# A change to a kernel

A Trainium2 kernel in Tile for eight cores. Each change is traced through the code before it is run; then its result is given, and at the end why.

## The inputs

From the reference program:

~~~python
kernel_name = 'mk_decoder_postln_d1_seqx_r4_de9041'
~~~

The reference program's inputs, by name, type and shape, before any split over the cores:

~~~text
x: bfloat16 [64, 128, 256]
ctx_1024: bfloat16 [64, 128, 256]
L0_attn_Wq: bfloat16 [256, 1024]
L0_attn_bq: bfloat16 [1024]
L0_attn_Wk: bfloat16 [256, 1024]
L0_attn_Wv: bfloat16 [256, 1024]
L0_attn_Wproj: bfloat16 [1024, 256]
L0_attn_bproj: bfloat16 [256]
L0_attn_Wr: bfloat16 [256, 160]
L0_attn_br: bfloat16 [160]
L0_attn_b_nd: bfloat16 [10, 256]
L0_xattn_Wq: bfloat16 [256, 256]
L0_xattn_Wk: bfloat16 [256, 256]
L0_xattn_Wv: bfloat16 [256, 256]
L0_xattn_Wo: bfloat16 [256, 256]
L0_ffn_w_gate: bfloat16 [8, 256]
L0_ffn_w_fc: bfloat16 [8, 128, 256]
L0_ffn_w_proj: bfloat16 [8, 256, 128]
~~~

## The kernel

This version passes the check below.

~~~python
from types import SimpleNamespace as NS
import numpy as np
from concourse import bass, mybir
from concourse.bass_isa import ReduceOp
from concourse.libnrt import (
    PhysicalAddress,
    get_dma_mask_from_physical,
    logical_to_physical_core_id,
)
BF = mybir.dt.bfloat16
F32 = mybir.dt.float32
I32 = mybir.dt.int32
U32 = mybir.dt.uint32
ALU = mybir.AluOpType
ACTF = mybir.ActivationFunctionType
AX = mybir.AxisListType
NB = 8
CHUNKS = ((0, 2), (2, 2), (4, 2), (6, 1), (7, 1))
UNITS = ((0, 2), (2, 2), (4, 2), (6, 2))
SCHED = """
br/0/ rr.0/0/ br/1/ rr.0/2/ rr.0/1/ qp.0.2/0/ rr.0/3/ qp.0.3/0/ qp.0.2/1/ kp.0.2/0/ qp.0.3/1/ kp.0.3/0/
kp.0.2/1/s kp.0.7/0/ kp.0.3/1/v qp.0.4/0/ kp.0.7/1/s kp.0.5/0/ qp.0.4/1/ qp.0.5/0/ kp.0.5/1/s kp.0.0/0/
qp.0.5/1/ kp.0.1/0/ kp.0.0/1/v mr.0/0/ qp.0.0/0/ kp.0.1/1/v qp.1.4/0/ qp.0.0/1/ qp.0.1/0/ qp.1.4/1/ kp.0.6/0/
qp.0.1/1/ v.3.0/0/ kp.0.6/1/s qp.0.7/0/ v.3.0/1/v kp.1.6/0/ qp.0.7/1/ rr.1/0/ kp.1.6/1/v rr.1/2/ v.0.0/0/
rr.1/1/ v.1.1/0/ v.0.0/1/s rr.1/3/ v.0.1/0/ v.1.1/1/v qp.0.6/0/ v.0.1/1/v lr.1.0/0/ qp.0.6/1/ kp.0.4/0/
lr.0.0/0/ kp.0.4/1/s l1.0.0/0/ l1.1.0/0/ l1.0.0/1/ v2.1/0/ qp.1.5/0/ v2.1/1/v l1.1.0/1/ v.1.0/0/ l1.0.0/2/
lr.2.1/0/ v.1.0/1/v qp.1.5/1/ qp.1.1/0/ l1.1.0/2/ v.3.1/0/ qp.1.1/1/ a1.0.0/0/ rs.6/0/ a1.0.0/1/ v.3.1/1/s
lr.1.1/0/ a1.0.0/2/ rs.3/0/ l1.1.1/0/ l1.2.1/0/ rs.0/0/ l1.1.1/1/ v.2.0/0/ rs.1/0/ kp.1.3/0/ v.2.0/1/v l1.2.1/1/
l1.1.1/2/ qp.1.0/0/ kp.1.3/1/v lr.0.1/0/ qp.1.0/1/ l1.2.1/2/ a1.1.0/0/ a1.1.0/1/ a1.1.1/0/ a1.1.1/1/ a1.1.0/2/
lr.3.0/0/ rs.5/0/ l1.0.1/0/ a1.1.1/2/ l1.3.0/0/ rs.2/0/ l1.0.1/1/ k2.0.0/0/ rs.7/0/ qp.1.7/0/ k2.0.0/1/v
l1.3.0/1/ l1.0.1/2/ qp.1.3/0/ kp.1.2/0/ qp.1.7/1/ l1.3.0/2/ t1.1/0/ qp.1.3/1/ t1.1/2/ lr.2.0/0/ kp.1.2/1/s
t1.1/3/v rs.4/0/ a1.0.1/0/ t1.1/1/ a1.0.1/1/ lr.3.1/0/ a1.0.1/2/ j1.1/0/ t1.0/0/ j1.1/1/ t1.0/2/ t1.0/1/
l1.2.0/0/ l1.3.1/0/ t1.0/3/s j1.1/2/ a1.3.0/0/ a1.3.0/1/ l1.2.0/1/ kp.1.1/0/ j1.1/3/ a1.3.0/2/ j1.0/0/ l1.3.1/1/
l1.2.0/2/ j1.1/4/ kp.1.0/0/ kp.1.1/1/s j1.0/1/ l1.3.1/2/ v.6.0/0/ kp.1.0/1/s qp.1.2/0/ j1.0/2/ v.6.0/1/v j1.0/3/
v.4.0/0/ qp.1.2/1/ k2.0.1/0/ j1.0/4/ v.4.0/1/v v.2.1/0/ k2.0.1/1/s a1.2.0/0/ a1.2.0/1/ v.2.1/1/s x1.0/0/
lr.6.0/0/ a1.2.0/2/ x1.0/1/s v2.0/0/ q2.0/0/ v2.0/1/v qp.1.6/0/ q2.0/1/ a1.3.1/0/ a1.3.1/1/ l1.6.0/0/ qp.1.6/1/
a1.3.1/2/ l2.0.0/0/ l1.6.0/1/ x1.1/0/ v.5.0/0/ x1.1/1/v t1.3/0/ l2.0.0/1/ v.5.0/1/v t1.3/2/ l1.6.0/2/ v2.3/0/
lr.4.0/0/ t1.3/3/v t1.3/1/ l2.0.0/2/ q2.1/0/ v2.3/1/s l2.0.1/0/ q2.1/1/ l1.4.0/0/ a1.2.1/0/ l2.0.1/1/ a1.2.1/1/
j1.3/0/ a1.2.1/2/ l1.4.0/1/ l2.0.1/2/ kp.1.5/0/ j1.3/1/ kp.1.4/0/ kp.1.5/1/s l1.4.0/2/ t1.2/0/ j1.3/2/ t1.2/2/
kp.1.4/1/v t1.2/1/ l2.1.1/0/ j1.3/3/ l2.1.0/0/ t1.2/3/s a1.6.0/0/ a1.6.0/1/ j1.3/4/ a2.0/0/ l2.1.1/1/ a1.6.0/2/
j1.2/0/ l2.1.0/1/ a2.0/1/ l2.1.1/2/ v.4.1/0/ j1.2/1/ t2.0/0/ kp.1.7/0/ v.4.1/1/s l2.1.0/2/ t2.0/1/v a1.4.0/0/
j1.2/2/ a1.4.0/1/ lr.4.1/0/ kp.1.7/1/v j1.2/3/ sf/0/ lr.5.1/0/ a1.4.0/2/ l1.4.1/0/ j1.2/4/ l1.5.1/0/ l1.4.1/1/
x1.3/0/ sf/1/ a2.1/0/ x1.3/1/v j2.0/0/ l1.5.1/1/ a2.1/1/ q2.3/0/ l1.4.1/2/ lr.5.0/0/ j2.0/1/ x1.2/0/ q2.3/1/
l1.5.0/0/ l1.5.1/2/ t2.1/0/ x1.2/1/v a1.4.1/0/ j2.0/2/ l1.5.0/1/ a1.4.1/1/ v2.2/0/ t2.1/1/v a1.4.1/2/ lr.6.1/0/
j2.0/3/ v2.2/1/s q2.2/0/ l1.5.0/2/ j2.1/0/ j2.0/4/ q2.2/1/ t1.4/0/ j2.1/1/ t1.4/2/ l1.6.1/0/ t1.4/1/ a1.5.0/0/
t1.4/3/v l1.6.1/1/ a1.5.0/1/ v.5.1/0/ j2.1/2/ fz/0/ a1.5.0/2/ j2.1/3/ v.6.1/0/ v.5.1/1/s l1.6.1/2/ l2.2.1/0/
j2.1/4/ l2.2.0/0/ v.6.1/1/v l2.2.1/1/ a1.5.1/0/ a1.5.1/1/ j1.4/0/ a1.5.1/2/ l2.2.0/1/ l2.2.1/2/ mx.0/0/ mx.0/2/
j1.4/1/ v.7.1/0/ mx.0/1/s mx.0/3/s l2.2.0/2/ t1.5/0/ v.7.1/1/v t1.5/2/ t1.5/1/ mr.0/1/ l2.3.0/0/ j1.4/2/
t1.5/3/s l2.3.1/0/ mr.0/2/ j1.4/3/ a1.6.1/0/ l2.3.0/1/ a1.6.1/1/ j1.5/0/ j1.4/4/ a1.6.1/2/ mr.0/3/ l2.3.1/1/
l2.3.0/2/ fc.0.2/0/ mr.0/4/ lr.7.1/0/ fc.0.2/1/ l2.3.1/2/ fc.0.0/0/ j1.5/1/ lr.7.0/0/ mg.0/0/ j1.5/2/ a2.3/0/
mr.1/0/ fc.0.0/1/ mg.0/1/v t1.6/0/ j1.5/3/ a2.3/1/ t1.6/2/ mg.0/2/ t1.6/1/ a2.2/0/ j1.5/4/ fc.0.1/0/ t1.6/3/s
a2.2/1/ t2.3/0/ fc.0.3/0/ fc.0.1/1/ t2.3/1/v j2.3/0/ fc.0.3/1/ t2.2/0/ l1.7.1/0/ j2.3/1/ t2.2/1/s x1.5/0/
mg.0/3/ l1.7.1/1/ x1.4/0/ j2.2/0/ x1.5/1/v j1.6/0/ j2.3/2/ x1.4/1/v j2.3/3/ j2.2/1/ k2.1.0/0/ j2.3/4/ q2.5/0/
j2.2/2/ k2.1.0/1/s k2.1.1/0/ j1.6/1/ l1.7.1/2/ q2.5/1/ l1.7.0/0/ k2.1.1/1/v v2.5/0/ l1.7.0/1/ j2.2/3/ v.7.0/0/
j1.6/2/ j2.2/4/ l2.5.1/0/ j1.6/3/ v2.5/1/s hg.0.0/0/ yr.0/0/ v.7.0/1/s hg.0.3/0/ l1.7.0/2/ mx.1/0/ mx.1/2/
j1.6/4/ l2.5.1/1/ y.0.0/0/ mx.1/3/v hg.0.2/0/ q2.4/0/ a1.7.0/0/ hg.0.1/0/ mx.1/1/s a1.7.0/1/ l2.5.0/0/ l2.5.1/2/
q2.4/1/ a1.7.0/2/ mr.1/1/ y.0.1/0/ l2.5.0/1/ mr.1/2/ a1.7.1/0/ a1.7.1/1/ y.0.2/0/ a1.7.1/2/ v2.4/0/ l2.5.0/2/
mr.1/3/ l2.4.1/0/ v2.4/1/s y.0.3/0/ mr.1/4/ l2.4.1/1/ x1.6/0/ t1.7/0/ t1.7/2/ x1.6/1/s mo.0/0/ l2.4.1/2/
l2.4.0/0/ t1.7/1/ a2.5/0/ l2.4.0/1/ q2.6/0/ t1.7/3/v mo.0/1/ v2.6/0/ a2.5/1/ j1.7/0/ q2.6/1/ l2.4.0/2/ mo.0/2/
v2.6/1/s t2.5/0/ mo.0/3/ l2.6.1/0/ j1.7/1/ a2.4/0/ t2.5/1/s
|
send 0
|
l2.6.1/1/ l2.6.0/0/ j1.7/2/ mg.1/0/ a2.4/1/ j1.7/3/ fc.1.0/0/ l2.6.0/1/ mg.1/1/v l2.6.1/2/ t2.4/0/ j1.7/4/
j2.5/0/ t2.4/1/v mg.1/2/ fc.1.0/1/ x1.7/0/ j2.5/1/ j2.4/0/ l2.6.0/2/ x1.7/1/v fc.1.2/0/ j2.5/2/ j2.4/1/ mr.2/0/
q2.7/0/ fc.1.2/1/ a2.6/0/ j2.5/3/ q2.7/1/ fc.1.1/0/ j2.4/2/ j2.5/4/ j2.4/3/ fc.1.3/0/ a2.6/1/ mg.1/3/ fc.1.1/1/
l2.7.0/0/ j2.4/4/ fc.1.3/1/ t2.6/0/ mx.2/0/ l2.7.0/1/ mx.2/2/ t2.6/1/v v2.7/0/ mx.2/1/v mx.2/3/v v2.7/1/v
mr.2/1/ j2.6/0/ mr.2/2/ l2.7.1/0/ j2.6/1/ mr.2/3/ l2.7.1/1/ yr.1/0/ l2.7.0/2/ mr.2/4/ l2.7.1/2/ hg.1.1/0/
mg.2/0/ fc.2.3/0/ hg.1.0/0/ mg.2/1/s hg.1.3/0/ mr.3/0/ mg.2/2/ a2.7/0/ j2.6/2/ fc.2.3/1/ y.1.0/0/ hg.1.2/0/
j2.6/3/ a2.7/1/ y.1.1/0/ j2.6/4/ t2.7/0/ yr.2/0/ gd/0/ fc.2.2/0/ t2.7/1/s j2.7/0/ mg.2/3/ fc.2.2/1/ y.1.2/0/
j2.7/1/ y.1.3/0/ fc.2.1/0/ j2.7/2/ mo.1/0/ gd/1/ j2.7/3/ fc.2.0/0/ fc.2.1/1/ fc.2.0/1/ j2.7/4/ mo.1/1/ gd/2/
mx.3/0/ mx.3/2/ mx.3/1/v mx.3/3/s mo.1/2/ fc.3.0/0/ hg.2.1/0/ mo.1/3/ mr.3/1/ hg.2.0/0/ fc.3.1/0/ fc.3.0/1/
|
send 1
|
mr.3/2/ y.2.0/0/ fc.3.1/1/ hg.2.2/0/ y.2.1/0/ mr.3/3/ hg.2.3/0/ y.2.2/0/ mr.3/4/ y.2.3/0/ mo.2/0/ mg.3/0/
fc.3.3/0/ mg.3/1/s hg.3.0/0/ fc.3.3/1/ fc.3.2/0/ mo.2/1/ hg.3.0/1/ hg.3.1/0/ fc.3.2/1/ yr.3/0/ mo.2/2/ y.3.0/0/
hg.3.1/1/ hg.3.2/0/ mo.2/3/ hg.3.3/0/ hg.3.2/1/
|
send 2
|
y.3.1/0/ hg.3.3/1/ y.3.2/0/ y.3.3/0/ mo.3/0/ mo.3/1/ mo.3/2/ mo.3/3/
|
send 3
|
send 4
|
flag
"""
def input_shard_spec():
    ax = ("core_a", "core_b", "hbm")
    return {"x": (ax, None, None), "ctx_1024": (ax, None, None)}
def _rank0_route(arm):
    me = arm.logical % 8
    par = arm.node_id_4 & 1
    src = logical_to_physical_core_id(arm.logical, par, trn_type="TRN2")
    assert src == arm.pa.phys, (src, arm.pa.phys)
    dst = logical_to_physical_core_id(arm.logical - me, par, trn_type="TRN2")
    return me, PhysicalAddress.from_phys(dst), get_dma_mask_from_physical(src, dst)
class K:
    def __init__(self, tc, ins, outs):
        full = lambda h: h[(slice(None),) * len(h.shape)]
        self.tc, self.nc = tc, tc.nc
        self.ins = {k: full(v) for k, v in ins.items()}
        self.out = full(outs[0])
        self.alt = 0
    def evac(self, out, in_, eng):
        nc = self.nc
        if eng == "s":
            nc.scalar.copy(out=out, in_=in_)
        else:
            nc.vector.tensor_copy(out, in_)
    def mm(self, out, lhsT, rhs, start, stop):
        self.nc.tensor.matmul(out, lhsT=lhsT, rhs=rhs, start=start, stop=stop, skip_group_check=True)
    def ps(self, shape, dt=F32):
        return self.psmm.tile(shape, dt, name="mm", tag="mm")
    def tr4(self, dst, srcs, eng="v"):
        c = NS()
        def pe():
            blocks = srcs()
            c.p = self.ps([128, len(blocks), 128], BF)
            for i, s in enumerate(blocks):
                self.nc.tensor.transpose(c.p[:, i, :], s, self.ident[:])
        return [pe, lambda e=eng: self.evac(dst(), c.p[:], e)]
    def go(self, chunks):
        for f in chunks:
            f()
    def setup(self):
        nc, ins, C = self.nc, self.ins, self.const
        x, ctx = ins["x"], ins["ctx_1024"]
        par = (np.arange(128) // 16) % 2
        cst = np.zeros((128, 10), np.float32)
        cst[:, 0:8] = np.arange(8)[None, :]
        cst[:, 8] = par == 0
        cst[:, 9] = par == 1
        cdr = nc.inline_tensor(cst, name="cst_tab")
        self.cst = C.tile([128, 10], F32, name="cst")
        self.xs = C.tile([128, NB, 256], BF, name="xs", tag="wD")
        wr = C.tile([128, 2, 160], BF, name="wr")
        wq = C.tile([128, 2, 1024], BF, name="wq", tag="wA")
        wk = C.tile([128, 2, 1024], BF, name="wk", tag="wB")
        wv = C.tile([128, 2, 1024], BF, name="wv", tag="wC")
        self.wproj = C.tile([128, 8, 256], BF, name="wproj")
        wg_r = C.tile([128, 256], BF, name="wg_r")
        bq_r = C.tile([128, 128], BF, name="bq_r")
        brb = C.tile([128, 160], BF, name="brb")
        bpb = C.tile([128, 256], BF, name="bpb")
        bnd = C.tile([128, 128], BF, name="bnd")
        self.mhalf = C.tile([128, 8], F32, name="mhalf")
        nc.vector.memset(self.mhalf[:], -0.5)
        warm = C.tile([128, 512], BF, name="warm", tag="wR")
        nc.vector.memset(warm[:].bitcast(F32), 0.0)
        act0 = C.tile([128, 1], F32, name="act0")
        nc.scalar.activation(act0[:], self.mhalf[:, 0:1], ACTF.Exp)
        wqv = ins["L0_attn_Wq"].rearrange("(k p) n -> p k n", p=128)
        wkv = ins["L0_attn_Wk"].rearrange("(k p) n -> p k n", p=128)
        self.xT = C.tile([128, 2, NB, 128], BF, name="xT")
        def load_xT(h):
            nc.sync.dma_start_transpose(out=self.xT[:, :, h * 4:h * 4 + 4, :].rearrange("p k b t -> p k (b t)"),
                                        in_=x[h * 4:h * 4 + 4].rearrange("b t e -> (b t) e"))
        load_xT(0)
        nc.scalar.dma_start(out=wr[:], in_=ins["L0_attn_Wr"].rearrange("(k p) n -> p k n", p=128))
        nc.scalar.dma_start(out=brb[:], in_=ins["L0_attn_br"].partition_broadcast(128))
        nc.gpsimd.dma_start(out=bnd[0:10, :], in_=ins["L0_attn_b_nd"][:, 0:128])
        nc.gpsimd.dma_start(out=bq_r[0:8, :], in_=ins["L0_attn_bq"].rearrange("(m p) -> m p", p=128))
        for h in range(2):
            cols = slice(h * 512, h * 512 + 512)
            nc.sync.dma_start(out=wq[:, :, cols], in_=wqv[:, :, cols])
            nc.sync.dma_start(out=wk[:, :, cols], in_=wkv[:, :, cols])
        self.load_xT = load_xT
        self.ident = C.tile([128, 128], BF, name="ident")
        rev = C.tile([128, 260], BF, name="rev")
        for tl, mul, base, n in ((self.ident, -1, 0, 128), (rev, 1, -127, 260)):
            nc.gpsimd.memset(tl[:], 1.0)
            nc.gpsimd.affine_select(out=tl[:], in_=tl[:], pattern=[[mul, n]], compare_op=ALU.is_equal,
                                    fill=0.0, base=base, channel_multiplier=1)
        self.iota8 = self.cst[:, 0:8]
        self.pmask = self.cst[:, 8:10]
        self.rblk = C.tile([128, 11, 12, 128], BF, name="rblk")
        nc.vector.memset(self.rblk[:, 0:3].rearrange("p a b c -> p (a b c)").bitcast(F32), 0.0)
        nc.gpsimd.memset(self.rblk[:, 3:11].rearrange("p a b c -> p (a b c)").bitcast(F32), 0.0)
        self.QT = [C.tile([128, 8, 512], BF, name=f"QT{h}") for h in range(2)]
        self.KT = [C.tile([128, 8, 512], BF, name=f"KT{h}") for h in range(2)]
        self.V = [C.tile([128, 16, 65], BF, name=f"V{b}") for b in range(NB)]
        self.K2 = [C.tile([128, 2, 512], BF, name=f"K2{h}") for h in range(2)]
        self.V2 = [C.tile([128, 16, 17], BF, name=f"V2{b}") for b in range(NB)]
        p = self.ps([128, 512])
        for i in range(7):
            self.mm(p[:], warm[:, 0:128], warm[:], True, True)
        bndS = C.tile([128, 12 * 130], BF, name="bndS")
        nc.vector.memset(bndS[:].bitcast(F32), 0.0)
        pq = self.ps([128, 128], BF)
        nc.tensor.transpose(pq[:, 0:8], bq_r[0:8, :], self.ident[0:8, 0:8])
        self.bq = C.tile([128, 8], F32, name="bq")
        nc.vector.tensor_copy(self.bq[:], pq[:, 0:8])
        pb = self.ps([128, 128], BF)
        nc.tensor.transpose(pb[:, 0:10], bnd[0:10, :], self.ident[0:10, 0:10])
        nc.vector.tensor_copy(bndS[:].rearrange("p (a b) -> p a b", b=130)[:, :, 0:10],
                              pb[:, 0:10].unsqueeze(1).to_broadcast([128, 12, 10]))
        self.bndS, self.rev, self.wr, self.brb = bndS, rev, wr, brb
        self.xwT = {n: C.tile([128, 2, 256], BF, name="xwT" + n) for n in ("k", "v", "q", "o")}
        self.cT = C.tile([128, 2, NB, 128], BF, name="cT")
        self.wfcT = C.tile([128, 2, 8, 128], BF, name="wfcT")
        self.wpjT = C.tile([128, 8, 2, 128], BF, name="wpjT")
        self.rdr = [nc.dram_tensor(f"r_dram{h}", [128, 10, 64], BF) for h in range(2)]
        for b in range(NB):
            nc.gpsimd.memset(self.V[b][:, :, 64:65], 1.0)
            nc.gpsimd.memset(self.V2[b][:, :, 16:17], 1.0)
        self.sel = C.tile([128, 8, 128], BF, name="sel")
        for e in range(8):
            nc.gpsimd.tensor_copy(self.sel[:, e, :], self.ident[:, e:e + 1].to_broadcast([128, 128]))
        self.xb = C.tile([128, NB, 256], F32, name="xb")
        self.bpb, self.cdr = bpb, cdr
        self.wq, self.wk, self.wv = wq, wk, wv
        self.wg_r = wg_r
        self.rs = C.tile([128, 2, NB, 16], F32, name="rs")
        self.rs1, self.rs2 = self.rs[:, 0], self.rs[:, 1]
        self.ones = C.tile([128, 128], BF, name="ones")
        nc.gpsimd.memset(self.ones[:], 1.0)
        self.x1 = [C.tile([128, 256], BF, name=f"x1_{b}") for b in range(NB)]
        self.x2 = [C.tile([128, 256], BF, name=f"x2_{b}") for b in range(NB)]
    def rel(self, h):
        nc, c = self.nc, NS(p={})
        def pe(b):
            p = c.p[b] = self.ps([128, 2, 160])
            for i in range(2):
                for k in range(2):
                    self.mm(p[:, i, :], self.xT[:, k, h * 4 + b + i, :], self.wr[:, k, :], i == 0 and k == 0, k == 1)
        def dv(b):
            if b == 0:
                c.r = self.const.tile([128, 10, 4, 16], BF, name="rsb", tag=f"rsb{h}")
            nc.vector.tensor_tensor(
                out=c.r[:, :, b:b + 2, :].rearrange("p n b h -> p b n h"),
                in0=c.p[b][:].rearrange("p b (h n) -> p b n h", n=10),
                in1=self.brb[:].rearrange("p (h n) -> p n h", n=10).unsqueeze(1).to_broadcast([128, 2, 10, 16]), op=ALU.add)
            if b == 2:
                nc.sync.dma_start(out=self.rdr[h][:], in_=c.r[:].rearrange("t n b h -> t n (b h)"))
                self.loads(h)
        return [lambda: pe(0), lambda: dv(0), lambda: pe(2), lambda: dv(2)]
    def loads(self, h):
        nc, ins = self.nc, self.ins
        tr = nc.sync.dma_start_transpose
        if h == 0:
            self.load_xT(1)
            nc.sync.dma_start(out=self.wv[:], in_=ins["L0_attn_Wv"].rearrange("(k p) n -> p k n", p=128))
        else:
            nc.sync.dma_start(out=self.xs[:], in_=ins["x"].rearrange("b t e -> t b e"))
            nc.sync.dma_start(out=self.cst[:], in_=self.cdr[:])
            nc.sync.dma_start(out=self.bpb[:], in_=ins["L0_attn_bproj"].partition_broadcast(128))
        for tp in range(12):
            t0, g0 = 117 - 11 * tp, 0
            if t0 < 0:
                t0, g0 = 0, -t0
            n = 11 - g0
            nc.sync.dma_start(out=self.rblk[tp * 10:tp * 10 + 10, g0:11, 11 - tp, h * 64:h * 64 + 64],
                              in_=self.rdr[h][t0:t0 + n].rearrange("g n c -> n g c"))
        if h == 0:
            tr(out=self.xwT["k"][:], in_=ins["L0_xattn_Wk"])
            tr(out=self.cT[:].rearrange("p k b t -> p k (b t)"), in_=ins["ctx_1024"].rearrange("b t e -> (b t) e"))
            tr(out=self.xwT["v"][:], in_=ins["L0_xattn_Wv"])
        else:
            for n in ("q", "o"):
                tr(out=self.xwT[n][:], in_=ins["L0_xattn_W" + n])
            nc.sync.dma_start(out=self.wproj[:], in_=ins["L0_attn_Wproj"].rearrange("(k p) n -> p k n", p=128))
            nc.sync.dma_start(out=self.wg_r[0:8, :], in_=ins["L0_ffn_w_gate"])
            tr(out=self.wfcT[:].rearrange("p k e i -> p k (e i)"), in_=ins["L0_ffn_w_fc"].rearrange("e i h -> (e i) h"))
            tr(out=self.wpjT[:].rearrange("p e k i -> p (e k i)"), in_=ins["L0_ffn_w_proj"].rearrange("e h i -> (e h) i"))
    def toep(self):
        c = NS()
        def pe():
            c.p = self.ps([128, 138])
            for tp in range(12):
                self.mm(c.p[0:120, :], self.bndS[:, tp * 120:tp * 120 + 120], self.rev[:, tp * 11:tp * 11 + 138],
                        tp == 0, tp == 11)
        def dv():
            self.brev = self.const.tile([128, 138], BF, name="brev")
            self.nc.vector.tensor_scalar(out=self.brev[0:120, :], in0=c.p[0:120, :], scalar1=8.0, scalar2=None,
                                         op0=ALU.mult)
        return [pe, dv]
    def resid(self, b):
        return [lambda: self.nc.gpsimd.tensor_tensor(out=self.xb[:, b, :], in0=self.xs[:, b, :], in1=self.bpb[:],
                                                     op=ALU.add)]
    def setup_f(self):
        c = NS()
        def pe():
            c.p = self.ps([128, 2, 128], BF)
            for k in range(2):
                self.nc.tensor.transpose(c.p[:, k, 0:8], self.wg_r[0:8, k * 128:(k + 1) * 128], self.ident[0:8, 0:8])
        def ev():
            self.wgT = self.const.tile([128, 2, 8], BF, name="wgT")
            self.nc.vector.tensor_copy(self.wgT[:], c.p[:, :, 0:8])
        return [pe, ev]
    def mm2(self, c, shape, lhsT, rhs):
        c.p = self.ps(shape)
        for k in range(2):
            self.mm(c.p[:], lhsT(k), rhs(k), k == 0, k == 1)
    def q_proj(self, hf, m):
        c = NS()
        xT = lambda k: self.xT[:, k, hf * 4:hf * 4 + 4, :].rearrange("p b t -> p (b t)")
        return [lambda: self.mm2(c, [128, 512], lambda k: self.wq[:, k, m * 128:(m + 1) * 128], xT),
                lambda: self.nc.scalar.activation(self.QT[hf][:, m, :], c.p[:], ACTF.Identity,
                                                  bias=self.bq[:, m:m + 1])]
    def k_proj(self, hf, m):
        c = NS()
        xT = lambda k: self.xT[:, k, hf * 4:hf * 4 + 4, :].rearrange("p b t -> p (b t)")
        return [lambda: self.mm2(c, [128, 512], lambda k: self.wk[:, k, m * 128:(m + 1) * 128], xT),
                lambda e="v": self.evac(self.KT[hf][:, m, :], c.p[:], e)]
    def v_proj(self, b, h):
        c = NS()
        return [lambda: self.mm2(c, [128, 512], lambda k: self.xT[:, k, b, :],
                                 lambda k: self.wv[:, k, h * 512:(h + 1) * 512]),
                lambda e="v": self.evac(self.V[b][:, h * 8:h * 8 + 8, 0:64],
                                        c.p[:].rearrange("p (h d) -> p h d", d=64), e)]
    def k2_proj(self, hf, m):
        c = NS()
        cT = lambda k: self.cT[:, k, hf * 4:hf * 4 + 4, :].rearrange("p b t -> p (b t)")
        return [lambda: self.mm2(c, [128, 512], lambda k: self.xwT["k"][:, k, m * 128:(m + 1) * 128], cT),
                lambda e="v": self.evac(self.K2[hf][:, m, :], c.p[:], e)]
    def v2_proj(self, b):
        c = NS()
        return [lambda: self.mm2(c, [128, 256], lambda k: self.cT[:, k, b, :], lambda k: self.xwT["v"][:, k, :]),
                lambda e="v": self.evac(self.V2[b][:, :, 0:16], c.p[:].rearrange("p (h d) -> p h d", d=16), e)]
    def softmax_p(self, c, scale, safe):
        nc = self.nc
        def ex():
            c.P = self.work.tile([128, 8, 128], BF, name="P", tag="P", bufs=4)
            src = c.lg[:].rearrange("p a j t -> p (a j t)")
            if not safe:
                nc.scalar.activation(c.P[:].rearrange("p s t -> p (s t)"), src, ACTF.Exp, scale=scale)
                return
            z = self.const.tile([128, 1024], F32, name="z", tag="wC")
            mx = self.const.tile([128, 1024], F32, name="mx", tag="wD")
            nc.scalar.mul(z[:], src, scale)
            nc.gpsimd.affine_select(out=z[:].rearrange("p (s t) -> p s t", t=128),
                                    in_=z[:].rearrange("p (s t) -> p s t", t=128),
                                    pattern=[[0, 8], [1, 128]], compare_op=ALU.is_ge, fill=-1.0e30,
                                    base=0, channel_multiplier=-1)
            nc.gpsimd.partition_all_reduce(mx[:], z[:], channels=128, reduce_op=ReduceOp.max)
            nc.vector.tensor_tensor(out=z[:], in0=z[:], in1=mx[:], op=ALU.subtract)
            nc.scalar.activation(c.P[:].rearrange("p s t -> p (s t)"), z[:], ACTF.Exp)
        def mask():
            nc.gpsimd.affine_select(out=c.P[:], in_=c.P[:], pattern=[[0, 8], [1, 128]], compare_op=ALU.is_ge,
                                    fill=0.0, base=0, channel_multiplier=-1)
        return [ex, mask]
    def lnorm(self, c, p, add, out):
        nc, S = self.nc, self.small
        def stat():
            c.r = self.work.tile([128, 256], F32, name="r", tag="r", bufs=3)
            c.st = S.tile([128, 6], F32, name="st", tag="st")
            nc.vector.tensor_tensor(out=c.r[:], in0=p(), in1=add(), op=ALU.add)
            nc.vector.bn_stats(c.st[:], c.r[:])
        def aggr():
            c.mv = S.tile([128, 2], F32, name="mv", tag="mv")
            c.ve = S.tile([128, 1], F32, name="ve", tag="ve")
            nc.vector.bn_aggr(c.mv[:], c.st[:])
            nc.vector.tensor_scalar(out=c.ve[:], in0=c.mv[:, 1:2], scalar1=1e-5, scalar2=None, op0=ALU.add)
        def pw():
            c.rstd = S.tile([128, 1], F32, name="rstd", tag="rstd")
            nc.gpsimd.tensor_tensor(out=c.rstd[:], in0=c.ve[:], in1=self.mhalf[:, 0:1], op=ALU.pow)
        def norm():
            nc.vector.tensor_scalar(out=out(), in0=c.r[:], scalar1=c.mv[:, 0:1], scalar2=c.rstd[:],
                                    op0=ALU.subtract, op1=ALU.mult)
        return [stat, aggr, pw, norm]
    def lr(self, b, gi):
        def pe():
            lg = self.LG[b, gi] = self.pslg.tile([128, 2, 4, 128], F32, name="lg", tag="lg")
            hsel = self.rblk[:, :, :, b * 16 + gi * 8:b * 16 + gi * 8 + 8].rearrange(
                "p g u (j a) -> p g u a j", a=2)
            lgt = lg[:].rearrange("p a j t -> p a t j")
            for g in range(11):
                u0 = 1 if g < 4 else 0
                for a in range(2):
                    t0 = 11 * u0 + g - 4
                    nu = 12 - u0
                    o = lgt[:, a, t0:t0 + 11 * (nu - 1) + 1:11, :]
                    self.mm(o, self.brev[0:120, 10 - g:138 - g], hsel[0:120, g, u0:12, a, :], g == 0, False)
        return [pe]
    def l1(self, b, gi, safe=False):
        hf, bl = b // 4, b % 4
        tk = slice(bl * 128, bl * 128 + 128)
        c = self.P1[b, gi] = NS()
        def pe():
            c.lg = self.LG.pop((b, gi))
            for j in range(4):
                m = gi * 4 + j
                for a in range(2):
                    rows = slice(a * 64, a * 64 + 64)
                    self.mm(c.lg[:, a, j, :], self.KT[hf][rows, m, tk], self.QT[hf][rows, m, tk], False, True)
        return [pe] + self.softmax_p(c, 0.125, safe)
    def av1(self, b, gi):
        nc = self.nc
        c = NS(av=[None, None])
        def pe(a2):
            P = self.P1[b, gi].P
            av = c.av[a2] = self.ps([128, 4, 65])
            for j2 in range(4):
                hl = a2 * 4 + j2
                self.mm(av[:, j2, :], P[:, (hl % 2) * 4 + hl // 2, :], self.V[b][:, gi * 8 + hl, :], True, True)
        def dv():
            if b not in self.A1:
                self.A1[b] = self.work.tile([128, 16, 64], BF, name="A", tag="A", bufs=2)
            rs = [self.rs1[:, b, gi * 8 + a2 * 4:gi * 8 + a2 * 4 + 4] for a2 in range(2)]
            for a2 in range(2):
                nc.vector.reciprocal(rs[a2], c.av[a2][:, :, 64])
            for a2 in range(2):
                h0 = gi * 8 + a2 * 4
                nc.vector.tensor_tensor(out=self.A1[b][:, h0:h0 + 4, :], in0=c.av[a2][:, :, 0:64],
                                        in1=rs[a2].unsqueeze(2).to_broadcast([128, 4, 64]), op=ALU.mult)
        return [lambda: pe(0), lambda: pe(1), dv]
    def t1(self, b):
        out = []
        for i in range(2):
            def dst(i=i):
                if b not in self.AT1:
                    self.AT1[b] = self.work.tile([128, 8, 128], BF, name="AT", tag="AT", bufs=2)
                return self.AT1[b][:, i * 4:i * 4 + 4, :]
            out += self.tr4(dst, lambda i=i: [self.A1[b][:, 2 * m:2 * m + 2, :].rearrange("p h d -> p (h d)")
                                              for m in range(i * 4, i * 4 + 4)], "sv"[i])
        return out
    def pj1(self, b):
        c = NS()
        def pe():
            AT = self.AT1.pop(b)
            c.p = self.ps([128, 256])
            for m in range(8):
                self.mm(c.p[:], AT[:, m, :], self.wproj[:, m, :], m == 0, m == 7)
        return [pe] + self.lnorm(c, lambda: c.p[:], lambda: self.xb[:, b, :], lambda: self.x1[b][:])
    def x1t(self, b):
        def dst():
            self.X1T[b] = self.work.tile([128, 2, 128], BF, name="x1T", tag="x1T", bufs=2)
            return self.X1T[b][:]
        return self.tr4(dst, lambda: [self.x1[b][:, k * 128:(k + 1) * 128] for k in range(2)], "s")
    def q2(self, b):
        nc, c = self.nc, NS()
        def pe():
            x1T = self.X1T.pop(b)
            c.p = self.ps([128, 2, 128])
            for m in range(2):
                for k in range(2):
                    self.mm(c.p[:, m, :], self.xwT["q"][:, k, m * 128:(m + 1) * 128], x1T[:, k, :],
                            m == 0 and k == 0, k == 1)
        def ev():
            qz = self.QZ[b] = self.work.tile([128, 2, 2, 128], BF, name="qz", tag="qz", bufs=2)
            for pr in range(2):
                nc.scalar.activation(qz[:, pr], c.p[:], ACTF.Copy, scale=self.pmask[:, pr:pr + 1])
        return [pe, ev]
    def l2(self, b, sg, safe=False):
        hf, bl = b // 4, b % 4
        tk = slice(bl * 128, bl * 128 + 128)
        c = self.P2[b, sg] = NS()
        def pe():
            qz = self.QZ[b]
            lg = c.lg = self.pslg.tile([128, 2, 4, 128], F32, name="lg", tag="lg")
            for m in range(2):
                for pr in range(2):
                    for a in range(2):
                        s = sg * 2 + a
                        rows = slice(s * 32, s * 32 + 32)
                        self.nc.tensor.matmul(lg[:, a, m * 2 + pr, :], lhsT=self.K2[hf][rows, m, tk],
                                              rhs=qz[rows, pr, m, :], start=True, stop=True, skip_group_check=True,
                                              tile_position=(s * 32, 0))
        return [pe] + self.softmax_p(c, 0.25, safe)
    def av2(self, b):
        nc, c = self.nc, NS()
        def pe():
            av = c.av = self.ps([128, 16, 17])
            for sg in range(2):
                P = self.P2[b, sg].P
                for a in range(2):
                    for m in range(2):
                        for pr in range(2):
                            h = m * 8 + (sg * 2 + a) * 2 + pr
                            self.mm(av[:, h, :], P[:, a * 4 + m * 2 + pr, :], self.V2[b][:, h, :], True, True)
        def dv():
            rs = self.rs2[:, b, :]
            nc.vector.reciprocal(rs, c.av[:, :, 16])
            A = self.A2[b] = self.work.tile([128, 16, 16], BF, name="A2", tag="A2", bufs=2)
            nc.vector.tensor_tensor(out=A[:], in0=c.av[:, :, 0:16], in1=rs.unsqueeze(2).to_broadcast([128, 16, 16]),
                                    op=ALU.mult)
        return [pe, dv]
    def t2(self, b):
        def dst():
            self.AT2[b] = self.work.tile([128, 2, 128], BF, name="A2T", tag="A2T", bufs=2)
            return self.AT2[b][:]
        return self.tr4(dst, lambda: [self.A2[b][:, k * 8:k * 8 + 8, :].rearrange("p h d -> p (h d)")
                                      for k in range(2)], "s")
    def pj2(self, b):
        c = NS()
        def pe():
            AT = self.AT2.pop(b)
            c.p = self.ps([128, 256])
            for k in range(2):
                self.mm(c.p[:], AT[:, k, :], self.xwT["o"][:, k, :], k == 0, k == 1)
        return [pe] + self.lnorm(c, lambda: c.p[:], lambda: self.x1[b][:], lambda: self.x2[b][:])
    def moe_x(self, u):
        b0, nb = UNITS[u]
        out = []
        for k in range(2):
            def dst(k=k):
                if u not in self.X2T:
                    self.X2T[u] = self.work.tile([128, 2, 4, 128], BF, name="x2T", tag="x2T", bufs=2)
                return self.X2T[u][:, k, 0:nb, :]
            out += self.tr4(dst, lambda k=k: [self.x2[b][:, k * 128:(k + 1) * 128] for b in range(b0, b0 + nb)],
                            "vs"[k])
        return out
    def moe_r(self, u):
        b0, nb = UNITS[u]
        nc, S, c = self.nc, self.small, NS()
        t = lambda n, shape, dt=F32: S.tile(shape, dt, name=n, tag=n + str(nb), bufs=1 if nb == 4 else 2)
        def zero():
            self.GZ[u] = self.work.tile([128, 4, 128], BF, name="gz", tag="gz", bufs=1)
            nc.gpsimd.memset(self.GZ[u][:], 0.0)
        def pe():
            x2T = self.X2T[u]
            c.p = self.ps([128, 4, 8])
            for i in range(nb):
                for k in range(2):
                    self.mm(c.p[:, i, :], x2T[:, k, i, :], self.wgT[:, k, :], i == 0 and k == 0, k == 1)
        def top():
            c.mx, c.ix, c.df = t("mx8", [128, nb, 8]), t("ix8", [128, nb, 8], U32), t("df", [128, nb])
            lgt = t("lgt", [128, nb, 8])
            nc.vector.tensor_copy(lgt[:], c.p[:, 0:nb])
            for i in range(nb):
                nc.vector.max(c.mx[:, i, :], lgt[:, i, :])
            nc.vector.tensor_tensor(out=c.df[:], in0=c.mx[:, :, 0], in1=c.mx[:, :, 1], op=ALU.subtract)
            for i in range(nb):
                nc.vector.max_index(c.ix[:, i, :], c.mx[:, i, :], lgt[:, i, :])
        def th():
            c.th = t("th", [128, nb])
            nc.scalar.activation(c.th[:], c.df[:], ACTF.Tanh, scale=0.5)
        def gate():
            gz = self.GZ[u]
            w12, ixf, ga = t("w12", [128, 2, nb]), t("ixf", [128, nb, 2]), t("ga", [128, 2, nb, 8])
            nc.vector.tensor_copy(ixf[:], c.ix[:, :, 0:2])
            io = self.iota8.unsqueeze(1).to_broadcast([128, nb, 8])
            for j in range(2):
                nc.vector.tensor_tensor(out=ga[:, j], in0=io,
                                        in1=ixf[:, :, j].unsqueeze(2).to_broadcast([128, nb, 8]), op=ALU.is_equal)
            nc.vector.tensor_scalar(out=w12[:, 0], in0=c.th[:], scalar1=0.5, scalar2=0.5, op0=ALU.mult, op1=ALU.add)
            nc.vector.tensor_scalar(out=w12[:, 1], in0=c.th[:], scalar1=-0.5, scalar2=0.5, op0=ALU.mult, op1=ALU.add)
            for j in range(2):
                nc.vector.tensor_tensor(out=ga[:, j], in0=ga[:, j],
                                        in1=w12[:, j].unsqueeze(2).to_broadcast([128, nb, 8]), op=ALU.mult)
            nc.vector.tensor_tensor(out=gz[:, 0:nb, 0:8], in0=ga[:, 0], in1=ga[:, 1], op=ALU.add)
        return [zero, pe, top, th, gate]
    def moe_g(self, u):
        nc, nb, c = self.nc, UNITS[u][1], NS()
        def dst():
            self.GT[u] = self.work.tile([128, 4, 128], BF, name="gT", tag="gT", bufs=2)
            return self.GT[u][:, 0:nb, :]
        def store():
            c.d = self.gdr[u]
            nc.scalar.dma_start(out=c.d[:], in_=self.GT[u][0:8, 0:nb, :].rearrange("p b t -> p (b t)"))
        def spread():
            self.GB[u] = self.const.tile([128, 8, nb * 128], BF, name="gB", tag=("wA", "wB")[u % 2])
            nc.scalar.dma_start(out=self.GB[u][:].rearrange("p e t -> p (e t)"),
                                in_=c.d[:].rearrange("e t -> (e t)").partition_broadcast(128))
        chunks = self.tr4(dst, lambda: [self.GZ[u][:, i, :] for i in range(nb)])
        return chunks if u == len(UNITS) - 1 else chunks + [store, spread]
    def moe_fc(self, u, s):
        nb = UNITS[u][1]
        T, ne = nb * 128, 4 // nb
        c = NS()
        def pe():
            c.p = self.ps([128, 512])
            for j in range(ne):
                for k in range(2):
                    self.mm(c.p[:, j * T:(j + 1) * T], self.wfcT[:, k, s * ne + j, :],
                            self.X2T[u][:, k, 0:nb].rearrange("p b t -> p (b t)"), j == 0 and k == 0, k == 1)
        def act():
            self.HM[u, s] = self.work.tile([128, 512], BF, name="hm", tag="hm", bufs=4)
            self.nc.scalar.activation(self.HM[u, s][:], c.p[:], ACTF.Gelu)
        return [pe, act]
    def moe_hg(self, u, s):
        nb = UNITS[u][1]
        T, ne = nb * 128, 4 // nb
        c = NS()
        def pe():
            c.p = self.ps([128, 512])
            for j in range(ne):
                self.mm(c.p[:, j * T:(j + 1) * T], self.sel[:, s * ne + j, :],
                        self.GT[u][:, 0:nb].rearrange("p b t -> p (b t)"), j == 0, True)
        def dv():
            self.HG[u, s] = self.work.tile([128, 4, 128], BF, name="hg", tag="hg", bufs=4)
            self.nc.vector.tensor_tensor(out=self.HG[u, s][:].rearrange("p b t -> p (b t)"), in0=c.p[:],
                                         in1=self.HM.pop((u, s))[:], op=ALU.mult)
        def dv_b():
            self.HG[u, s] = self.work.tile([128, 4, 128], BF, name="hg", tag="hg", bufs=4)
            self.nc.vector.tensor_tensor(out=self.HG[u, s][:].rearrange("p b t -> p (b t)"),
                                         in0=self.GB[u][:, s * ne:(s + 1) * ne, :].rearrange("p e t -> p (e t)"),
                                         in1=self.HM.pop((u, s))[:], op=ALU.mult)
        return [pe, dv] if u == len(UNITS) - 1 else [dv_b]
    def moe_yr(self, u):
        b0, nb = UNITS[u]
        def pe():
            self.Y[u] = self.pslg.tile([128, 4, 256], F32, name="y", tag="lg")
            for i in range(nb):
                self.mm(self.Y[u][:, i, :], self.ident[:], self.x2[b0 + i][:], i % 2 == 0, False)
        return [pe]
    def moe_y(self, u, s):
        nb = UNITS[u][1]
        ne = 4 // nb
        def pe():
            hg = self.HG.pop((u, s))
            for j in range(ne):
                for i in range(nb):
                    self.mm(self.Y[u][:, i, :], hg[:, j * nb + i, :],
                            self.wpjT[:, s * ne + j].rearrange("p k i -> p (k i)"), False, s * ne + j == 7)
        return [pe]
    def moe_o(self, u):
        b0, nb = UNITS[u]
        nc, S, c = self.nc, self.small, NS()
        t = lambda n, shape: S.tile(shape, F32, name=n, tag=n + str(nb), bufs=1 if nb == 4 else 2)
        def stat():
            c.mv, c.ve = t("omv", [128, nb, 2]), t("ove", [128, nb])
            st = t("ost", [128, nb, 6])
            for i in range(nb):
                nc.vector.bn_stats(st[:, i, :], self.Y[u][:, i, :])
            for i in range(nb):
                nc.vector.bn_aggr(c.mv[:, i, :], st[:, i, :])
            nc.vector.tensor_scalar(out=c.ve[:], in0=c.mv[:, :, 1], scalar1=1e-5, scalar2=None, op0=ALU.add)
        def pw():
            c.rstd = t("ors", [128, nb])
            nc.gpsimd.tensor_tensor(out=c.rstd[:], in0=c.ve[:], in1=self.mhalf[:, 0:nb], op=ALU.pow)
        def dv():
            c.nm = t("onm", [128, nb])
            nc.vector.scalar_tensor_tensor(out=c.nm[:], in0=c.mv[:, :, 0], scalar=-1.0, in1=c.rstd[:], op0=ALU.mult,
                                           op1=ALU.mult)
            for i in range(0, nb, 2):
                nc.vector.tensor_scalar(out=self.yout(b0 + i), in0=self.Y[u][:, i, :], scalar1=c.mv[:, i, 0:1],
                                        scalar2=c.rstd[:, i:i + 1], op0=ALU.subtract, op1=ALU.mult)
        def act():
            for i in range(1, nb, 2):
                nc.scalar.activation(self.yout(b0 + i), self.Y[u][:, i, :], ACTF.Identity, bias=c.nm[:, i:i + 1],
                                     scale=c.rstd[:, i:i + 1])
        return [stat, pw, dv, act]
    def yout(self, b):
        for c, (b0, nb) in enumerate(CHUNKS):
            if b0 <= b < b0 + nb:
                return self.ys[c][:, b - b0, :]
    def guard(self):
        nc, S, c = self.nc, self.small, NS()
        def cnt():
            rs = self.rs[:].rearrange("p a b h -> p (a b h)")
            g = S.tile([128, 256], F32, name="grd", tag="grd", bufs=1)
            g2 = S.tile([128, 256], F32, name="grd2", tag="grd2", bufs=1)
            cnt = S.tile([128, 1], F32, name="cnt", tag="cnt", bufs=1)
            c.cb = S.tile([128, 1], BF, name="cntb", tag="cntb", bufs=1)
            nc.vector.tensor_scalar(out=g[:], in0=rs, scalar1=1e-30, scalar2=None, op0=ALU.is_ge)
            nc.vector.scalar_tensor_tensor(out=g2[:], in0=rs, scalar=1e30, in1=g[:], op0=ALU.is_le, op1=ALU.mult,
                                           accum_out=cnt[:])
            nc.vector.tensor_copy(c.cb[:], cnt[:])
        def pe():
            c.p = self.ps([128, 1])
            self.mm(c.p[:], self.ones[:], c.cb[:], True, True)
        def fl():
            self.flag = S.tile([128, 1], F32, name="flag", tag="flag", bufs=1)
            nc.vector.tensor_copy(self.flag[:], c.p[:])
        return [cnt, pe, fl]
    def redo(self):
        for d in (self.A1, self.AT1, self.X2T):
            d.clear()
        for b in range(NB):
            for gi in range(2):
                self.go(self.lr(b, gi))
                self.go(self.l1(b, gi, True))
                self.go(self.av1(b, gi))
            for f in (self.t1, self.pj1, self.x1t, self.q2):
                self.go(f(b))
            for sg in range(2):
                self.go(self.l2(b, sg, True))
            for f in (self.av2, self.t2, self.pj2):
                self.go(f(b))
        for u in range(len(UNITS)):
            for f in (self.moe_x, self.moe_r, self.moe_g, self.moe_yr):
                self.go(f(u))
            for s in range(2 * UNITS[u][1]):
                for f in (self.moe_fc, self.moe_hg, self.moe_y):
                    self.go(f(u, s))
            self.go(self.moe_o(u))
    def run(self):
        tc, nc = self.tc, self.nc
        for n in ("LG", "P1", "A1", "AT1", "X1T", "QZ", "P2", "A2", "AT2", "HM", "HG", "X2T", "GZ", "GT", "GB", "Y"):
            setattr(self, n, {})
        ET = mybir.EngineType
        PE, ACT, DVE, POOL, SP = ET.PE, ET.Activation, ET.DVE, ET.Pool, ET.SP
        stages = dict(rr=self.rel, br=self.toep, qp=self.q_proj, kp=self.k_proj, v=self.v_proj,
                      k2=self.k2_proj, v2=self.v2_proj, sf=self.setup_f, rs=self.resid, lr=self.lr, l1=self.l1,
                      a1=self.av1, t1=self.t1, j1=self.pj1, x1=self.x1t, q2=self.q2, l2=self.l2, a2=self.av2,
                      t2=self.t2, j2=self.pj2, mx=self.moe_x, mr=self.moe_r, mg=self.moe_g, fc=self.moe_fc,
                      hg=self.moe_hg, yr=self.moe_yr, y=self.moe_y, mo=self.moe_o, gd=self.guard,
                      fz=lambda: [lambda: nc.vector.memset(flags[:], 0.0)])
        with (
            tc.sbuf_pool(name="const", bufs=1) as self.const,
            tc.sbuf_pool(name="work", bufs=2) as self.work,
            tc.sbuf_pool(name="small", bufs=4) as self.small,
            tc.psum_pool(name="pslg", bufs=2) as self.pslg,
            tc.psum_pool(name="psmm", bufs=4) as self.psmm,
        ):
            nch = len(CHUNKS)
            self.gdr = [nc.dram_tensor(f"gate_dram{u}", [8, nb * 128], BF) for u, (_, nb) in enumerate(UNITS)]
            flags = self.const.tile([128, 8, 1], F32, name="flags")
            self.every = [nc.dram_tensor(f"recv{c}", [8, nb, 128, 256], BF) for c, (_, nb) in enumerate(CHUNKS)]
            self.ys = [self.const.tile([128, nb, 256], BF, name=f"ys{c}") for c, (_, nb) in enumerate(CHUNKS)]
            outr = self.out.rearrange("(r b) t e -> r b t e", r=8)
            outv = self.out.rearrange("(r b) t e -> t r b e", r=8)
            with tc.manual_schedule(engines={PE, ACT, DVE, POOL, SP}):
                self.setup()
            built = {}
            def emit(toks):
                for tok in toks:
                    name, i, e = tok.split("/")
                    if name not in built:
                        f, *args = name.split(".")
                        built[name] = stages[f](*map(int, args))
                    f = built[name][int(i)]
                    with nc.named_scope("S_"+name.replace(".","_")+"_c"+i):
                        f(e) if e else f()
            parts = [p.split() for p in SCHED.split("|")]
            with tc.manual_schedule(engines={PE, ACT, DVE, POOL} | {SP}):
                emit(parts[0])
            with tc.collective(replica_groups=[list(range(8))], shared_outs=[e[:] for e in self.every] + [flags[:]],
                               sems=2 * nch + 1) as cc:
                def send(c, sem):
                    src, (b0, nb) = self.ys[c], CHUNKS[c]
                    cc.wait_entry_barrier(synchronizes=[self.every[c][:]])
                    for arm in tc.SwitchCoreId([POOL, SP], n=256):
                        me, dst, mask = _rank0_route(arm)
                        if me:
                            cc.remote_dma(self.every[c][me].rearrange("j p e -> p j e"),
                                          src[:], remote_sem=sem,
                                          pid=dst.pnc, routing_id=dst.rid, dma_engine_mask=mask)
                        else:
                            n = 0
                            for k in range(1, 8):
                                s = logical_to_physical_core_id(arm.logical + k, arm.node_id_4 & 1, trn_type="TRN2")
                                n += bin(get_dma_mask_from_physical(s, arm.pa.phys)).count("1")
                            cc.wait_inc(sem, n, acquire=[self.every[c][:]])
                            nc.sync.dma_start(out=outr[1:8, b0:b0 + nb], in_=self.every[c][1:8])
                    nc.sync.dma_start(out=outv[:, 0, b0:b0 + nb, :], in_=src[:])
                def flag():
                    cc.remote_dma_broadcast_einops(flags[:], self.flag[:], remote_sem=cc.sems[2 * nch],
                                                   repeat="R p f -> S p R f")
                for part in parts[1:]:
                    if part[0] == "flag":
                        flag()
                    elif part[0] == "send":
                        send(int(part[1]), cc.sems[int(part[1])])
                    else:
                        with tc.manual_schedule(engines={PE, ACT, DVE, POOL}):
                            emit(part)
                cc.wait_inc(cc.sems[2 * nch], 16, acquire=[flags[:]])
                fm = self.const.tile([128, 1], F32, name="fm")
                fi = self.const.tile([128, 1], I32, name="fi")
                nc.vector.tensor_reduce(fm[:], flags[:, :, 0], axis=AX.X, op=ALU.min)
                nc.vector.tensor_copy(fi[:], fm[:])
                v = nc.values_load(fi[0:1, 0:1], min_val=0, max_val=128 * 256)
                with tc.If(v != 128 * 256):
                    self.redo()
                    for c in range(nch):
                        send(c, cc.sems[nch + c])
def kernel(tc, ins, outs):
    K(tc, ins, outs).run()
~~~

## The check

Each version is built for the chip and then run in the instruction-level simulator with its race detector on. The run must end, and the outputs must be finite and agree with the reference within bounds. A version can fail by a data race, a semaphore race, a deadlock, NaN or inf, wrong values, a read of memory that it has not written, or a refusal by the build. The simulator fills memory that was never written with NaN and refuses most reads of bytes that still belong to an earlier tile. Tile gives a tile its slot at its first write; tiles of one tag take their slots in the order in which the code first writes them, while other ready work may be reordered; a deadlock over slots is found when the kernel is built. The race detector takes semaphore waits and drains, with what follows from them, as order. Queue order serves between TensorE's matmuls and transposes, except in the row-tile case below; on another engine it does not order a compute instruction's write after an earlier compute instruction's read, whatever the distance. It also counts as data races, when nothing orders them, two engines on one PSUM bank and 32-partition quadrant, reads included; two matmuls from different row tiles of one tiling mode into one bank and quadrant; and two Pool instructions in which different Q7 cores both read or both write the same 16 partitions, the cores being counted from each operand's start partition. A wait on an engine's compute instruction covers its earlier compute instructions. Most reads of SBUF or PSUM bytes last written under another tensor's name are refused, padding included.

## Change 1, to the kernel above

~~~diff
--- before.py
+++ after.py
@@ -714,8 +714,7 @@
                         f, *args = name.split(".")
                         built[name] = stages[f](*map(int, args))
                     f = built[name][int(i)]
-                    with nc.named_scope("S_"+name.replace(".","_")+"_c"+i):
-                        f(e) if e else f()
+                    f(e) if e else f()
             parts = [p.split() for p in SCHED.split("|")]
             with tc.manual_schedule(engines={PE, ACT, DVE, POOL} | {SP}):
                 emit(parts[0])
@@ -755,7 +754,7 @@
                 nc.vector.tensor_reduce(fm[:], flags[:, :, 0], axis=AX.X, op=ALU.min)
                 nc.vector.tensor_copy(fi[:], fm[:])
                 v = nc.values_load(fi[0:1, 0:1], min_val=0, max_val=128 * 256)
-                with tc.If(v != 128 * 256):
+                with tc.If(v != 128 * 256 - 1):
                     self.redo()
                     for c in range(nch):
                         send(c, cc.sems[nch + c])
~~~

### Trace

1. Hunk 1 drops `with nc.named_scope("S_"+...)` around `f(e) if e else f()`; it touches no buffer, bank, semaphore or tag. Hunk 2 turns `tc.If(v != 128 * 256)` into `tc.If(v != 128 * 256 - 1)`; it touches the compare constant in the branch that holds `self.redo()` and five more `send` calls on `cc.sems[nch + c]`.

2. Hunk 1: is `f` still called once per token with the same argument? The line is unchanged apart from indentation, and `built[name][int(i)]` is computed before it. The scope only carried a name.

3. Hunk 2, value of `v`. `rs` holds 2*8*16 = 256 reciprocals per partition. With ordinary sums every `is_ge 1e-30` and `is_le 1e30` holds, so `cnt` = 256, exact in bf16. The ones matmul gives 128*256 = 32768 in fp32. Each core broadcasts it, `tensor_reduce` takes the min, and `fi` = 32768, within `max_val`. The old test was false; 32768 != 32767 is true, so every core takes the redo. All eight cores agree, since the minimum covers all of them.

4. Does the build change? The If body was traced before too, so tags, slots and operands are the same. What is new is execution of the body.

5. Are the redo's inputs still alive? `lr` reads `rblk` and `brev`; `l1` reads QT, KT; `av1` reads V; `pj1` reads `xb`, `wproj`. None is written in the redo. `z` takes tag wC (4096 bytes, formerly wv) and `mx` takes wD (4096 bytes, formerly xs). Only `v_proj` reads wv and only `resid` reads xs; neither is in `redo`. GB reuses wA and wB, and `q_proj`/`k_proj` are not repeated.

6. Dictionaries: A1, AT1 and X2T are cleared, so the `not in` tests allocate again. LG, X1T, HM and HG were popped; P1, P2, QZ, GT, GZ and Y are overwritten before being read. First trip b=0, gi=0: `lr` makes a new lg, `l1` pops it. Last trip b=7, gi=1 does the same.

7. Safe softmax values. `z` = scale*logits, fully written from two PSUM banks. `affine_select` keeps t >= p and fills -1e30. The all-reduce gives each column's maximum over keys; t = p always survives, so the maximum is finite. z - mx is at most 0, masked entries give exp 0, and `mask()` zeroes them again. Column sums are at least near 1, so the reciprocals are finite. The result is the same softmax.

8. PSUM flags under the automatic order: in `moe_yr`, i=0 starts the bank and i=1 relies on cleared bits. i=0 needs x2[0], produced before x2[1], and comes first in code. In `moe_r`, i0k0 starts the bank and comes first in code; i0k1 and i1k1 follow their k0 partners on the same columns. `l1` puts a=0 and a=1 in different banks, so row tiles stay apart.

9. Pool: `affine_select` then `partition_all_reduce` on `z` crosses Q7 cores; the Trainium skill says a wait is needed there. It is a tracked read after write on `z` inside Tile, and all operands start at partition 0, so the cores' partitions match.

10. Second sends. Semaphores 5 to 9 are fresh, with sems = 11 and 10 the flag; rank 0 waits for the same count `n` from seven writers. `ys[c]` is rewritten after its earlier local readers, which Tile tracks. The output written twice on rank 0 is a tracked local overwrite.

11. Can a peer's second write to `every[c]` on rank 0 meet rank 0's first `outr` copy? The flag broadcast reads `self.flag`, which does not depend on that copy, and `wait_entry_barrier` already passes five times in the main path. No printed line carries the copy's completion to the peers; what `synchronizes` does inside the library is not shown. In time, a whole serial redo separates the two, so values are not at risk. Whether it counts as a race stays open.

12. Forecast: the redo runs on every core and recomputes the same result from live inputs. The riskiest access is the second remote write into `every[c]`; the line meant to cover it is `cc.wait_entry_barrier(synchronizes=[self.every[c][:]])`. A data race there is the main possible failure, ranked below a pass.

Verdict before the run: it passes the check (chance of passing: 60 in 100).

### Result

The version failed with a data race.

~~~text
concourse.bass_interp.WorkerRaceCondition: Worker process crashed during simulation: 1 (exit code 1)
Worker 1 raised bass_rust.RaceCondition: Multi-core race on recv0: prior op issued by core 0, current op issued by core 2 (detected on core 0)
WRITE(recv0) without proper synchronization with prior op READ(recv0) that updates DMAHW1_88 to 112, but this WRITE only waited on DMAHW1_88 >= 96. The prior op is SDMA packets on HWDGE queue of SP (qSPDynamicHW) engines 0,1,2,3,4,5,6 (#45 on engine 0).
Prior Instruction I-2220 :  SP DMACopy wait:S[Pool_sequencer_88]>=1 out=[dt.bfloat16@out_set+262144:[[262144, 7], [32768, 2], [1, 32768]]] in=[dt.bfloat16@recv0_set+65536:[[65536, 7], [32768, 2], [1, 32768]]] queue=qSPDynamicHW mode=Copy oob_is_err=True cce_op=AluOpType.bypass single_packet=False ant_dge_precooked=False  update:S[DMAHW1_88]+=16 layer=timed_kernel
Current Instruction I-6586 :  PL RemoteDMAHostgenTriggerAnt out=[dt.bfloat16@recv0_set+131072:[[256, 128], [32768, 2], [1, 256]]] in=[dt.bfloat16@ys0_110_set:[[512, 128], [1, 512]]] local_sem_update=SyncUpdate(sync_type='semaphore', id=136, ant_name='DMAHOSTGEN3_88', update_mode='sem-add-imm', update_value=16, update_reg=None) dma_engine_masks=[65535] alu_ops=[0] n_srcs=[1] n_dsts=[1] dst_core_ids=[4] dst_routing_ids=[0] dst_write_sems=[106] dst_write_sem_names=['collective_5_88'] src_core_ids=[256] src_read_sems=[256] src_read_sem_names=['']  layer=timed_kernel
Prior Instruction Traceback:
File "kernel.py", line 762, in kernel
K(tc, ins, outs).run()
File "kernel.py", line 747, in run
send(int(part[1]), cc.sems[int(part[1])])
File "kernel.py", line 738, in send
nc.sync.dma_start(out=outr[1:8, b0:b0 + nb], in_=self.every[c][1:8])
~~~

## Trying a fix

Step 11 found it: core 0's I-2220 copies recv0 to `outr`, raising DMAHW1_88 to 112; core 2's I-6586, the redo's send on collective_5_88, is ordered only after 96. Chunks 1 to 4 repeat it. Separate redo receive buffers remove the reuse without any acknowledgement.

~~~diff
--- before.py
+++ after.py
@@ -701,5 +701,5 @@
             self.gdr = [nc.dram_tensor(f"gate_dram{u}", [8, nb * 128], BF) for u, (_, nb) in enumerate(UNITS)]
             flags = self.const.tile([128, 8, 1], F32, name="flags")
-            self.every = [nc.dram_tensor(f"recv{c}", [8, nb, 128, 256], BF) for c, (_, nb) in enumerate(CHUNKS)]
+            self.every = [nc.dram_tensor(f"recv{c}", [8, nb, 128, 256], BF) for c, (_, nb) in enumerate(CHUNKS + CHUNKS)]
             self.ys = [self.const.tile([128, nb, 256], BF, name=f"ys{c}") for c, (_, nb) in enumerate(CHUNKS)]
             outr = self.out.rearrange("(r b) t e -> r b t e", r=8)
@@ -721,11 +721,11 @@
             with tc.collective(replica_groups=[list(range(8))], shared_outs=[e[:] for e in self.every] + [flags[:]],
                                sems=2 * nch + 1) as cc:
-                def send(c, sem):
+                def send(c, sem, recv):
                     src, (b0, nb) = self.ys[c], CHUNKS[c]
-                    cc.wait_entry_barrier(synchronizes=[self.every[c][:]])
+                    cc.wait_entry_barrier(synchronizes=[recv[:]])
                     for arm in tc.SwitchCoreId([POOL, SP], n=256):
                         me, dst, mask = _rank0_route(arm)
                         if me:
-                            cc.remote_dma(self.every[c][me].rearrange("j p e -> p j e"),
+                            cc.remote_dma(recv[me].rearrange("j p e -> p j e"),
                                           src[:], remote_sem=sem,
                                           pid=dst.pnc, routing_id=dst.rid, dma_engine_mask=mask)
@@ -735,6 +735,6 @@
                                 s = logical_to_physical_core_id(arm.logical + k, arm.node_id_4 & 1, trn_type="TRN2")
                                 n += bin(get_dma_mask_from_physical(s, arm.pa.phys)).count("1")
-                            cc.wait_inc(sem, n, acquire=[self.every[c][:]])
-                            nc.sync.dma_start(out=outr[1:8, b0:b0 + nb], in_=self.every[c][1:8])
+                            cc.wait_inc(sem, n, acquire=[recv[:]])
+                            nc.sync.dma_start(out=outr[1:8, b0:b0 + nb], in_=recv[1:8])
                     nc.sync.dma_start(out=outv[:, 0, b0:b0 + nb, :], in_=src[:])
                 def flag():
@@ -745,5 +745,5 @@
                         flag()
                     elif part[0] == "send":
-                        send(int(part[1]), cc.sems[int(part[1])])
+                        send(int(part[1]), cc.sems[int(part[1])], self.every[int(part[1])])
                     else:
                         with tc.manual_schedule(engines={PE, ACT, DVE, POOL}):
@@ -758,5 +758,5 @@
                     self.redo()
                     for c in range(nch):
-                        send(c, cc.sems[nch + c])
+                        send(c, cc.sems[nch + c], self.every[nch + c])
 def kernel(tc, ins, outs):
     K(tc, ins, outs).run()
~~~

The main path keeps recv0 to recv4; the redo writes and reads recv5 to recv9, each once, with its own semaphore, so no remote write meets an earlier read. All ten enter `shared_outs`; the extra DRAM is 4 MiB per core. Repeated writes of `outr` are local to rank 0 and tracked. The main risk is a fault later in the redo that the first race hid, or a library limit on shared buffers; a pass is likelier. Chance of passing: 77 in 100.

The patched version passed the check.

The run bears out the cause: with separate receive buffers the redo's sends pass, and no second fault was hidden; the patched version was not run on a chip. The patch cures the fault, since no peer rewrites bytes that core 0 has read, and adds no wait. It gives up 4 MiB of DRAM and no part of the change. Chunks 1 to 4 are mended alike; no run tested them alone.

## Why change 1 failed

The rule is the detector's, from the message: a remote write needs the earlier read's completion. The fresh semaphore `cc.sems[nch + c]` separates the counts, not the buffer: `cc.wait_inc` on it makes core 0's own later accesses of `every[c]` wait and holds no peer's write. Before the change the same lines were protected because the condition was false and the branch never executed.

On a chip the whole redo lies between the read and the rewrite, so likely no harm would follow (not run); only the checker objects.

The trace in hindsight. Step 11 asked the right question and found no line that carries the copy's completion to the peers. It then let elapsed time settle the values, "a whole serial redo separates the two", and left the race open, although between a core's read and a peer's write the detector takes only semaphore waits and drains, with what follows from them, as order. It also leaned on the barrier: `wait_entry_barrier` having "already passes five times in the main path" says nothing about a buffer's second use, because each of those five calls guards a different `every[c]` used once.

Step 12 therefore ranked the race below a pass. Step 10's fresh semaphores are correct but do not protect the data; the patched version keeps them and adds fresh buffers. Step 3's arithmetic, 32768 against 32767, holds.

To carry over. When a change makes a dormant branch execute and that branch sends again into a peer's receive buffer, look for a semaphore path from the receiver's last read to the sender; elapsed work and a fresh arrival semaphore do not order the rewrite.
